# A change to a kernel

A Trainium2 kernel in raw Bass. Each change is traced through the code before it is run; then its result is given, and at the end why.

## The inputs

From the reference program:

~~~python
kernel_name = 'mk_decoder_preln_d1_seqx_r8_c6dde1'
~~~

The reference program's inputs, by name, type and shape:

~~~text
x: float32 [32, 64, 256]
ctx_1024: float32 [32, 64, 128]
fside_BxSx2_0: float32 [32, 64, 2]
L0_attn_Wq: float32 [256, 2048]
L0_attn_bq: float32 [2048]
L0_attn_Wk: float32 [256, 128]
L0_attn_bk: float32 [128]
L0_attn_Wv: float32 [256, 128]
L0_attn_bv: float32 [128]
L0_attn_Wo: float32 [2048, 256]
L0_attn_bo: float32 [256]
L0_xattn_Wq: float32 [256, 256]
L0_xattn_Wkv: float32 [128, 512]
L0_xattn_Wout: float32 [256, 256]
L0_xattn_bout: float32 [256]
L0_ffn_gate_w: float32 [16, 256]
L0_ffn_expert_up_w: float32 [16, 352, 256]
L0_ffn_expert_down_w: float32 [16, 256, 176]
L0_ffn_shared_up_w: float32 [704, 256]
L0_ffn_shared_down_w: float32 [256, 352]
~~~

## The kernel

This version passes the check below. Parts that the changes do not touch are left out, as marked.

~~~python
from contextlib import ExitStack
import concourse.bass as bass
from concourse import mybir
ALU = mybir.AluOpType
ACT = mybir.ActivationFunctionType
AX = mybir.AxisListType
F32 = mybir.dt.float32
BF16 = mybir.dt.bfloat16
I32 = mybir.dt.int32
U32 = mybir.dt.uint32
P = 128
D = 256
C2 = D // P
SEQ = 64
TOK = 2048
T = TOK // P
# ... lines 17 to 24 left out
REGION = TOK + P
ROW = D + 1 + E
PAD_TILE = E * REGION
INLOOP = T - 4
FT = T // 4
RING = 8
RT = (TOK * TOPK + E * (P - 1)) // P
RINGS = -(-RT // RING)
LAST = RT - (RINGS - 1) * RING
FULL = (RT - 2 * E + 1) // RING
ACC = TOK + P
EPS = 1e-5
XSCALE = float(HD) ** -0.5
ASCALE = 1.0 / 128.0
TWO_PI_HI = 6.28125
TWO_PI_LO = 6.283185307179586 - 6.28125
ROUND = 1.5 * 2.0 ** 23
PI_IN = 3.1415925
AHEAD = 3
def decoder_kernel(nc, x, ctxT, pos, wk, wv, bk, bv, wo, bo, xwq, xwk, xwv, xwout, xbout, gate, upw, downw,
                   supw, sdownw, identity, identity_b, head_mask, inject_rows, before, rope_freq, region_base, iota_e,
                   token_ids, pad_rows, tile_ids, ones_f, ones_b, out):
    with ExitStack() as ctx:
        def sb(name, shape, dt=F32):
            return ctx.enter_context(nc.sbuf_tensor(name, shape, dt))
        def sem(name):
            return ctx.enter_context(nc.semaphore(name))
        routed = nc.dram_tensor("routed", [PAD_TILE + P, ROW], F32).ap()
        acc = [nc.dram_tensor(f"acc{k}", [ACC, D], F32).ap() for k in range(2)]
        scores = ctx.enter_context(nc.psum_tensor("scores", [P, 2048], F32))
        B4, B5, B6, B7 = (ctx.enter_context(nc.psum_tensor(f"bank{k}", [P, 512], F32)) for k in range(4, 8))
        SB = [scores[:, 512 * k:512 * k + 512] for k in range(4)]
        ident = sb("ident", [P, P])
        hmask = sb("hmask", [P, 8])
        inj = sb("inj", [P, 512], BF16)
        tri = sb("tri", [P, P], BF16)
        ones = sb("ones", [P, P], BF16)
        identb = sb("identb", [P, P], BF16)
        onesf = sb("onesf", [P, 2 * E])
        base_e = sb("base_e", [P, E])
# ... lines 65 to 70 stand in the diff
        wv_s = sb("wv_s", [P, C2, P])
        bk_s = sb("bk_s", [P, 1])
        bv_s = sb("bv_s", [P, 1])
        wosum = sb("wosum", [P, D])
        bo_s = sb("bo_s", [P, D])
        xwq_s = sb("xwq_s", [P, C2, D])
        xwk_s = sb("xwk_s", [P, D])
        xwv_s = sb("xwv_s", [P, D])
        xwout_s = sb("xwout_s", [P, C2, D])
        xbout_s = sb("xbout_s", [P, D])
        gate_s = sb("gate_s", [P, C2, E])
        up_s = sb("up_s", [P, E, C2, 2 * INTER])
        down_s = sb("down_s", [HALF_I, E, 2, D])
        sup_s = sb("sup_s", [P, C2, 2, SIP])
        sdown_s = sb("sdown_s", [P, SC, D])
        xres = sb("xres", [P, T, D])
        xn3T_all = sb("xn3T_all", [P, T, D])
        cosq = sb("cosq", [P, 4, T])
        sinq = sb("sinq", [P, 4, T])
        nsin = sb("nsin", [P, 4, T])
        yspace = sb("yspace", [P, TOK])
        xspace = sb("xspace", [P, TOK])
        prob = sb("prob", [P, 2048])
        probT = sb("probT", [P, 16, P])
        ctxK = sb("ctxK", [P, P])
        ctxV = sb("ctxV", [P, P])
        st = [sb(f"st{k}", [P, 6]) for k in (1, 2)]
        ln = [(sb(f"mv{k}", [P, 2]), sb(f"lnv{k}", [P, 1]), sb(f"rs{k}", [P, 1]), sb(f"nt{k}", [P, 2]),
               sb(f"rstd{k}", [P, 1])) for k in (1, 2)]
        mv_x = sb("mv_x", [P, T, 2])
        lnv_x = sb("lnv_x", [P, T])
        rs_x = sb("rs_x", [P, T])
        nt_x = sb("nt_x", [P, 2, T])
        rstd_x = sb("rstd_x", [P, T])
        xn1 = sb("xn1", [P, D])
        xn1T = sb("xn1T", [P, D])
        xbo = sb("xbo", [P, D])
        kT1 = sb("kT1", [P, P])
        vT1 = sb("vT1", [P, P])
        u1 = sb("u1", [P, D])
# ... lines 111 to 160 left out
        sloti = [sb(f"sloti{k}", [P, TOPK], I32) for k in range(3)]
# ... lines 162 to 164 left out
        tail_i = sb("tail_i", [1, E], I32)
# ... lines 166 to 175 left out
        tabT = sb("tabT", [1, 2, P], I32)
# ... lines 177 to 181 left out
        xg = [(xspace, probT_flat)[k % 2][:, ROW * (k // 2):ROW * (k // 2) + ROW] for k in range(RING)]
# ... lines 183 to 190 left out
        S = {name: sem(name) for name in (
            "aT_ev aTp_done a_done acc_zeroed agg0 agg1 agg2 angle_step av_done bn0 bn1 bn2 c1_in "
            "ctxK_in ctxV_in cw_done dn_done eidf_done eidx_done fin_add fin_step gate_done inj_done kT1_ev "
# ... lines 194 to 200 left out
            "v_done vblk_ev vblk_set w1_in w2_in wo0_in wo1_in wosum_step fold_bias wout_done wrec_done "
            "ws_step x0_in x1_done x2_done xTp_done xbo_done xbout_done xgT_ev xn1T_ev xn1Tp_done xn1_done "
            "xn2T_ev xn2Tp_done xn2_done xn3T_ev xn3Tp_done xn3_done xs_done xw_in y_done zero_set ").split()}
        S.update({f"xg_in{k}": sem(f"xg_in{k}") for k in range(RING)})
        S.update({f"added{k}": sem(f"added{k}") for k in range(2)})
        S.update({f"fin{q}_in{k}": sem(f"fin{q}_in{k}") for q in range(2) for k in range(4)})
        def ln_of(k, t):
            if k:
                return [buf[:] for buf in ln[k - 1]]
            return mv_x[:, t, :], lnv_x[:, t:t + 1], rs_x[:, t:t + 1], nt_x[:, :, t], rstd_x[:, t:t + 1]
        def tile_of(buf, t):
            return buf[:, bass.ds(t, 1), :].rearrange("p a d -> p (a d)")
        def hold(eng, count, k=0):
            if isinstance(count, int):
                return count
            eng.reg_add(spare[eng.engine, k], count, 0)
            return spare[eng.engine, k]
        def past_wait(eng):
            eng.wait_ge(S["zero_set"], 5)
        EARLY, LATE = (RT - 2) % 2, (RT - 1) % 2
        def fin_part(k, q):
            if q == EARLY:
                return xn3T_all[:, FT * k:FT * (k + 1), :]
            return (yspace, prob)[k // 2][:].rearrange("p (t d) -> p t d", d=D)[:, FT * (k % 2):FT * (k % 2) + FT, :]
        def first(t):
            return isinstance(t, int) and t == 0
        def early(n):
            return n - 4 if 4 <= n < T else None
        def more(n):
            return not isinstance(n, int) or n + 1 < T
        def gate_bank(t):
            return B7 if t == INLOOP else SB[0]
        def lift_bank(t):
            return B5 if t == INLOOP else SB[1]
        def down_bank(t):
            return B5 if t <= INLOOP else SB[2]
        def loop1(eng, body, ends=T):
            for n in range(ends):
                body(n, lambda k, n=n: 0 <= n - k < T)
        pos_rows = xn3T_all[0:2 * T, 0, 0:P]
        angle, turns, rest = (xn3T_all[:, k, 0:4 * T].rearrange("p (c t) -> p c t", t=T) for k in (1, 2, 3))
        def heads_last(w):
            return w.rearrange("p (r f m) -> p f r m", r=4, f=2, m=32)
# ... lines 244 to 258 stand in the diff
            sp.dma_start(xres[:, 2:T, :], x[2 * P:TOK, :].rearrange("(t p) d -> p t d", p=P)).then_inc(S["c1_in"], 16)
            sp.dma_start(xwv_s[:], xwv).then_inc(S["xw_in"], 16)
            sp.dma_start(xbout_s[:], xbout.partition_broadcast(P)).then_inc(S["xw_in"], 16)
            for dst, src in ((inj, inject_rows), (tri, before), (ones, ones_b), (identb, identity_b), (onesf, ones_f[:, 0:2 * E]),
                             (base_e, region_base), (iota, iota_e), (tokid, token_ids), (tileid, tile_ids), (pad, pad_rows)):
                sp.dma_start(dst[:], src).then_inc(S["c1_in"], 16)
            sp.dma_start(xwout_s[:], xwout.rearrange("(c p) n -> p c n", p=P)).then_inc(S["xw_in"], 16)
            sp.dma_start(gate_s[:], gate.rearrange("(c p) n -> p c n", p=P)).then_inc(S["xw_in"], 16)
            def step(n, live):
                if live(0) and not first(n):
                    sp.wait_ge(S["kp_done"], n)
                    sp.dma_start(ctxK[:], ctxT[:, bass.ds(n * P, P)]).then_inc(S["ctxK_in"], 16)
                if live(1):
                    if not first(n - 1):
                        sp.wait_ge(S["v_done"], n - 1)
                    sp.dma_start(ctxV[:], ctxT[:, bass.ds((n - 1) * P, P)]).then_inc(S["ctxV_in"], 16)
                if n == 1:
                    sp.dma_start(sup_s[:], supw).then_inc(S["sw_in"], 16)
                    sp.dma_start(sdown_s[:], sdownw.rearrange("(c p) n -> p c n", p=P)).then_inc(S["sw_in"], 16)
                if live(3):
                    d = n - 3
                    if first(d):
                        sp.wait_ge(S["zero_set"], 5)
                    for a in acc:
                        sp.dma_start(a[bass.ds(d * P, P), :], zeros[:]).then_inc(S["acc_zeroed"], 16)
                    sp.dma_start(up_s[:, bass.ds(d, 1), :, :].rearrange("p a c n -> p (a c n)"),
                                 upw[:, bass.ds(d, 1), :, :].rearrange("p a c n -> p (a c n)")).then_inc(S["rw_in"], 16)
                    sp.dma_start(down_s[:, bass.ds(d, 1), :, :].rearrange("p a c n -> p (a c n)"),
                                 downw[:, bass.ds(d, 1), :, :].rearrange("p a c n -> p (a c n)")).then_inc(S["rw_in"], 16)
            loop1(sp, step, T + AHEAD)
            for a in acc:
                sp.dma_start(a[TOK:ACC, :], zeros[:]).then_inc(S["acc_zeroed"], 16)
            sp.dma_start(routed[PAD_TILE:PAD_TILE + P, :], pad[:]).then_inc(S["pads_done"], 16)
            sp.wait_ge(S["tab_done"], 1)
            for k in range(3):
                sp.wait_ge(S[f"scattered{k}"], (T + 2 - k) // 3 * 16 * TOPK)
            for k in range(RING):
                row = sp.value_load(tabT[0:1, 0, k:k + 1], min_val=0, max_val=PAD_TILE)
                sp.dma_start(xg[k], routed[bass.ds(row, P), :]).then_inc(S[f"xg_in{k}"], 16)
            sp.wait_ge(S["tail_done"], 1)
            def next_rows(g, k):
                sp.wait_ge(S[f"added{k % 2}"], g * 16 * (RING // 2) - 16 * (RING // 2 - 1 - k // 2))
                row = sp.value_load(tabT[0:1, 0, bass.ds(g * RING + k, 1)], min_val=0, max_val=PAD_TILE)
                sp.dma_start(xg[k], routed[bass.ds(row, P), :]).then_inc(S[f"xg_in{k}"], 16)
            def pad_region(e):
                end = sp.value_load(tail_i[0:1, e:e + 1], min_val=e * REGION, max_val=e * REGION + TOK)
                sp.dma_start(routed[bass.ds(end, P), :], pad[:]).then_inc(S["pads_done"], 16)
            for e in range(E):
                next_rows(1 + e // RING, e % RING)
                pad_region(e)
            with sp.Fori(1 + E // RING, FULL) as g:
                for k in range(RING):
                    next_rows(g, k)
            sp.wait_ge(S["pads_done"], 16 * (E + 1))
            with sp.Fori(FULL, RINGS - 1) as g:
                for k in range(RING):
                    next_rows(g, k)
            for k in range(LAST):
                next_rows(RINGS - 1, k)
# ... lines 318 to 324 stand in the diff
                sp.dma_start(out[FT * P * k:FT * P * (k + 1), :].rearrange("(t p) d -> p t d", p=P),
                             xres[:, FT * k:FT * (k + 1), :]).then_inc(S["out_done"], 16)
            sp.wait_ge(S["out_done"], 64)
        @block.gpsimd
        def _(pool):
            pool.memset(zeros[:], 0.0).then_inc(S["zero_set"], 1)
            pool.memset(p1[:], 0.0).then_inc(S["zero_set"], 1)
            pool.memset(mstack[:], 0.0).then_inc(S["zero_set"], 1)
            pool.memset(macc[:], 0.0).then_inc(S["zero_set"], 1)
            pool.memset(gmax[:], -1.0).then_inc(S["zero_set"], 1)
            pool.memset(vblk[:], 0.0).then_inc(S["vblk_set"], 1)
            pool.wait_ge(S["vblk_set"], 1)
# ... lines 337 to 343 stand in the diff
            def next_xbo(t):
                if not first(t):
                    pool.wait_ge(S["x1_done"], t)
                pool.tensor_tensor(xbo[:], tile_of(xres, t), bo_s[:], op=ALU.add).then_inc(S["xbo_done"], 1)
            def next_xbout(t):
                pool.wait_ge(S["x1_done"], t + 1)
                if first(t):
                    pool.wait_ge(S["xw_in"], 80)
# ... lines 352 to 360 stand in the diff
                pool.wait_ge(S["tok_done"], t + 1)
                pool.wait_ge(S["cw_done"], t + 1)
                pool.wait_ge(S["slots_done"], t + 1)
                for k in range(TOPK):
                    pool.indirect_dma_start(routed, bass.IndirectOffsetOnAxis(ap=sloti[t % 3][:, k:k + 1], axis=0),
                                            xrow[t % 3], None).then_inc(S[f"scattered{t % 3}"], 16)
            pool.wait_ge(S["bo2_done"], 1)
            next_xbo(0)
            def step(n, live):
                b, d = n - 1, n - 3
                if live(4):
                    scatter(n - 4)
# ... lines 373 to 378 stand in the diff
                if live(3):
                    token(d)
                pool.wait_ge(S["ks_done"], n + 1)
                pool.tensor_tensor(kr[:], kr[:], ks[:], op=ALU.add).then_inc(S["ksum_done"], 1)
            loop1(pool, step)
            scatter(T - 4)
            next_xbout(T - 1)
            token(T - 3)
            token(T - 2)
            token(T - 1)
            scatter(T - 3)
            scatter(T - 2)
# ... lines 391 to 404 stand in the diff
                for k in range(RING):
                    add(g * RING + k, k, g * 16 * (RING // 2) + 16 * (k // 2))
            for k in range(LAST):
                g = RINGS - 1
                add(g * RING + k, k, g * 16 * (RING // 2) + 16 * (k // 2))
        @block.scalar
        def _(act):
            act.dma_start(ident[:], identity).then_inc(S["pos_in"], 16)
            for c in range(2):
                act.dma_start(pos_rows[T * c:T * c + T, :], pos[4 * c, :].rearrange("(t p) -> t p", p=P)).then_inc(S["pos_in"], 16)
            act.dma_start(prob[:].rearrange("p (h n) -> p h n", n=D),
# ... lines 416 to 421 stand in the diff
                act.wait_ge(S[LN[k]["agg"]], t + 1)
                act.activation(lnv[:], mv[:, 1:2], ACT.Ln, bias=EPS).then_inc(S[LN[k]["lnv"]], 1)
                act.wait_ge(S[LN[k]["lnv"]], t + 1)
                act.activation(rs[:], lnv[:], ACT.Exp, scale=-0.5).then_inc(S[LN[k]["rs0"]], 1)
            def rsqrt_rest():
                act.wait_ge(S["agg0"], T)
                act.activation(lnv_x[:, 4:T], mv_x[:, 4:T, 1], ACT.Ln, bias=EPS).then_inc(S["lnv0"], 1)
                act.wait_ge(S["lnv0"], 5)
                act.activation(rs_x[:, 4:T], lnv_x[:, 4:T], ACT.Exp, scale=-0.5).then_inc(S["rs00"], 1)
            def next_xn1T(t):
                act.wait_ge(S["xn1Tp_done"], t + 1)
                act.activation(xn1T[:], B4[:, 0:D], ACT.Copy).then_inc(S["xn1T_ev"], 1)
            def next_u(t):
                act.wait_ge(S["u_done"], t + 1)
                act.activation(u1[:], B4[:, D:2 * D], ACT.Copy).then_inc(S["u_ev"], 1)
            def next_qkv(t):
                if first(t):
                    act.wait_ge(S["qkv1_done"], 1)
                else:
                    act.wait_ge(S["u_done"], t + 1)
                act.activation(kT1[:], B4[:, 0:P], ACT.Identity, bias=bk_s[:]).then_inc(S["kT1_ev"], 1)
                act.activation(vT1[:], B4[:, P:2 * P], ACT.Identity, bias=bv_s[:]).then_inc(S["vT1_ev"], 1)
                if first(t):
                    act.wait_ge(S["fold_step"], 1)
                    act.activation(wvT[:], SB[2][:, 0:D], ACT.Copy).then_inc(S["fold_step"], 1)
                else:
                    next_u(t)
            rsqrt(0, 0)
            act.preload_act_table_set("silu_and_others")
            next_xn1T(0)
            act.wait_ge(S["angle_step"], 7)
            act.activation(rest, angle, ACT.Abs).then_inc(S["table_step"], 1)
            act.activation(sinq[:], angle, ACT.Sin).then_inc(S["table_step"], 1)
            act.activation(nsin[:], angle, ACT.Sin, scale=-1.0).then_inc(S["table_step"], 1)
            act.wait_ge(S["table_step"], 1)
            act.activation(cosq[:], rest, ACT.Sin, scale=-1.0, bias=1.5707963267948966).then_inc(S["table_step"], 1)
            act.preload_act_table_set("natural_log_exp_and_others")
            act.wait_ge(S["w1_in"], 64)
            next_qkv(0)
            def probabilities(t, h):
                act.wait_ge(S["inj_done"], 2 * t + 1 + h)
                if h == 0 and not first(t):
                    act.wait_ge(S["av_done"], t)
                if first(t):
# ... lines 466 to 468 left out
            def shared_silu(t):
                act.wait_ge(S["supg_done"], t + 1)
                if not first(t):
                    act.wait_ge(S["saT_done"], t)
                act.activation(sg, gate_bank(t)[:, 0:SIP], ACT.Silu).then_inc(S["sg_done"], 1)
            def values(t):
                act.wait_ge(S["v_done"], t + 1)
                if first(t):
                    act.wait_ge(S["vblk_set"], 3)
# ... lines 478 to 490 left out
            def rotated_keys(t):
                act.wait_ge(S["kTp_done"], t + 1)
                if first(t):
                    act.wait_ge(S["vblk_set"], 4)
# ... lines 495 to 500 left out
            def rotated_queries(t):
                act.wait_ge(S["qTp_done"], t + 1)
                if not first(t):
# ... lines 504 to 511 left out
            def step(n, live):
# ... lines 513 to 519 left out
                if live(0):
                    for h in range(2):
                        r = slice(SEQ * h, SEQ * h + SEQ)
                        if h == 0:
                            act.wait_ge(S["nmx1_done"], a + 1)
                            if not first(a):
# ... lines 526 to 539 left out
                if first(a):
# ... lines 541 to 549 left out
                if first(a):
# ... lines 551 to 609 left out
        def _(dve):
# ... lines 611 to 613 left out
            def ln_stats(k, t):
                dve.bn_stats(st[k - 1][:] if k else st_x[:, t, :], tile_of(xres, t)).then_inc(S[LN[k]["bn"]], 1)
            def ln_step1(k, t):
                mv, _, rs, ntm, _ = ln_of(k, t)
                dve.wait_ge(S[LN[k]["rs0"]], t + 1)
                dve.tensor_scalar(ntm[:, 0:1], mv[:, 1:2], EPS, rs[:], ALU.add, ALU.mult).then_inc(S[LN[k]["nt"]], 1)
            def ln_step2(k, t):
                _, _, rs, ntm, _ = ln_of(k, t)
                dve.wait_ge(S[LN[k]["nt"]], 2 * t + 1)
                dve.tensor_scalar(ntm[:, 1:2], ntm[:, 0:1], rs[:], -0.5, ALU.mult, ALU.mult).then_inc(S[LN[k]["nt"]], 1)
            def ln_step3(k, t):
                _, _, rs, ntm, rstd = ln_of(k, t)
                dve.wait_ge(S[LN[k]["nt"]], 2 * t + 2)
                dve.tensor_scalar(rstd[:], ntm[:, 1:2], 1.5, rs[:], ALU.add, ALU.mult).then_inc(S[LN[k]["rstd"]], 1)
            def ln_step4(k, t, dst, name):
                mv, _, _, _, rstd = ln_of(k, t)
                dve.wait_ge(S[LN[k]["rstd"]], t + 1 if k else min(t + 1, 5))
                dve.tensor_scalar(dst[:], tile_of(xres, t), mv[:, 0:1], rstd[:], ALU.subtract, ALU.mult).then_inc(S[name], 1)
            dve.wait_ge(S["zero_set"], 5)
            dve.wait_ge(S["x0_in"], 16)
# ... lines 634 to 641 left out
            for f, w in enumerate((1.0, 0.01)):
                turn(dve.tensor_scalar(angle.rearrange("p (c f) t -> p c f t", f=2)[:, :, f, :],
                                       SB[3][:, 0:2 * T].rearrange("p (c t) -> p c t", t=T), w, None, ALU.mult))
            turn(dve.tensor_scalar(turns, angle, 1.0 / 6.283185307179586, ROUND, ALU.mult, ALU.add))
            turn(dve.tensor_scalar(turns, turns, ROUND, None, ALU.subtract))
            turn(dve.scalar_tensor_tensor(rest, turns, -TWO_PI_HI, angle, ALU.mult, ALU.add))
            turn(dve.scalar_tensor_tensor(angle, turns, -TWO_PI_LO, rest, ALU.mult, ALU.add))
# ... lines 649 to 653 left out
            def half_sum(h, buf):
                dve.wait_ge(S[f"wo{h}_in"], 16)
                for k, w in enumerate((1024, 512, D)):
                    if k:
                        dve.wait_ge(S["wosum_step"], 3 * h + k)
                    dve.tensor_tensor(buf[:, 0:w], buf[:, 0:w], buf[:, w:2 * w], op=ALU.add).then_inc(S["wosum_step"], 1)
# ... lines 660 to 668 left out
            def ln_rest():
                var, rs, nt0, nt1 = mv_x[:, 4:T, 1], rs_x[:, 4:T], nt_x[:, 0, 4:T], nt_x[:, 1, 4:T]
                dve.wait_ge(S["rs00"], 5)
                dve.scalar_tensor_tensor(nt0, var, EPS, rs, ALU.add, ALU.mult).then_inc(S["nt0"], 1)
                dve.wait_ge(S["nt0"], 9)
                dve.scalar_tensor_tensor(nt1, nt0, -0.5, rs, ALU.mult, ALU.mult).then_inc(S["nt0"], 1)
                dve.wait_ge(S["nt0"], 10)
                dve.scalar_tensor_tensor(rstd_x[:, 4:T], nt1, 1.5, rs, ALU.add, ALU.mult).then_inc(S["rstd0"], 1)
# ... lines 677 to 696 left out
            def groups_mask(d):
                after(d, 5)
                dve.tensor_tensor(gm[:], ghot[:, 0, :], ghot[:, 1, :], op=ALU.add).then_inc(S["r_step"], 1)
            def masked(d):
                after(d, 6)
                dve.tensor_tensor(msc[:].rearrange("p (g e) -> p g e", g=GROUPS), lex[:].rearrange("p (g e) -> p g e", g=GROUPS),
                                  gm[:, :, None].to_broadcast([P, GROUPS, E // GROUPS]), op=ALU.mult).then_inc(S["r_step"], 1)
# ... lines 704 to 719 left out
            def weigh_experts(d, c=None):
# ... lines 721 to 725 left out
                dve.scalar_tensor_tensor(wsum1[:], lsum[:], 1e-20, wsum[:], ALU.mult, ALU.add).then_inc(S["r_step"], 1)
# ... lines 727 to 732 left out
                dve.tensor_reduce(self32[:], ehot[:].rearrange("p k e -> p e k"), AX.X, ALU.add).then_inc(S["r_step"], 1)
# ... lines 734 to 738 left out
                dve.tensor_tensor(msel[:], msc[:], self32[:], op=ALU.mult).then_inc(S["msel_done"], 1)
# ... lines 740 to 743 left out
                dve.tensor_scalar(xrow[d % 3][:, D + 1:ROW], msel[:], wrec[:], None, ALU.mult).then_inc(S["cw_done"], 1)
            def slots_products(d):
                dve.wait_ge(S["slotE_done"], d + 1)
                dve.tensor_tensor(slot4[:], ehot[:], slotE[:, None, :].to_broadcast([P, TOPK, E]), op=ALU.mult) \
# ... lines 748 to 754 left out
            def shared_product(t):
                dve.wait_ge(S["sg_done"], t + 1)
                dve.wait_ge(S["supu_done"], t + 1)
                if not first(t):
                    dve.wait_ge(S["sdn_done"], t)
                dve.tensor_tensor(saT, sg, lift_bank(t)[:, 0:SIP], op=ALU.mult).then_inc(S["saT_done"], 1)
            def shared_sum(t):
                dve.wait_ge(S["sdn_done"], t + 1)
                dve.tensor_tensor(tile_of(xres, t), down_bank(t)[:, 0:D], tile_of(xres, t), op=ALU.add).then_inc(S["xs_done"], 1)
# ... lines 764 to 772 left out
            def count(d):
                dve.wait_ge(S["pre_done"], d + 1)
                dve.tensor_tensor(macc[:], macc[:], self32[:], op=ALU.add).then_inc(S["macc_done"], 1)
            def positions(d):
                dve.wait_ge(S["pre_done"], d + 1)
                dve.tensor_tensor(slotE[:], B7[:, 0:E], base_e[:], op=ALU.add).then_inc(S["slotE_done"], 1)
# ... lines 779 to 784 left out
            def divided(c):
                dve.wait_ge(S["avT_step"], 3 * c + 2)
                dve.wait_ge(S["qsum_done"], min(c + 2, T))
                dve.tensor_tensor(o2.rearrange("p (b h d) -> p b h d", h=2, d=HD),
                                  avT[:, :, 0:16].rearrange("p b (h d) -> p b h d", d=HD),
                                  rden[:, :, :, None].to_broadcast([P, 16, 2, HD]), op=ALU.mult).then_inc(S["avT_step"], 1)
            def turned_back(c):
                dve.wait_ge(S["avT_step"], 3 * c + 3)
                if not first(c):
# ... lines 794 to 800 left out
            def exponential_sum(a):
                dve.wait_ge(S["p1_done"], 2 * a + 2)
                if not first(a):
                    dve.wait_ge(S["x1_done"], a)
                dve.reciprocal(rsum1[:], sum1[:]).then_inc(S["rsum1_done"], 1)
            def queries_sum(b):
                dve.wait_ge(S["qs_done"], b + 1)
                dve.tensor_tensor(qs[:], qr[:], qs[:], op=ALU.add).then_inc(S["qsum_done"], 1)
            def best_and_rotated(n, a, b, c, d):
                cosine, odd, even = rope(B6, qr, qs, b, "qs_done")
                if more(n) and not first(d):
# ... lines 812 to 827 left out
                if first(d):
                    ln_rest()
                    normalised(0, n + 1)
                divided(c)
                if early(n) is not None:
                    shared_product(early(n))
                turned_back(c)
            def cross_out(c):
                dve.wait_ge(S["wout_done"], c + 1)
                dve.wait_ge(S["xbout_done"], c + 1)
                dve.tensor_tensor(tile_of(xres, c), B6[:, 0:D], xbout1[c % 2][:], op=ALU.add).then_inc(S["x2_done"], 1)
            def maxima_high(b):
                dve.wait_ge(S["max_done"], 2 * b + 2)
                dve.tensor_scalar(mstack[:, :, 0:8], mS[:], -1.0, None, ALU.mult).then_inc(S["mhi_done"], 1)
            def maxima_low(b):
                dve.wait_ge(S["mhi_done"], b + 1)
                dve.scalar_tensor_tensor(mstack[:, :, 8:16], mS[:], -1.0, mstack[:, :, 0:8], ALU.mult, ALU.subtract) \
                    .then_inc(S["mlo_done"], 1)
            def top_values(d):
                after(d, 7)
                dve.max(etop[:], msc[:]).then_inc(S["r_step"], 1)
            def top_experts(d):
                after(d, 8)
                dve.max_index(eidx[:], etop[:], msc[:]).then_inc(S["eidx_done"], 1)
                dve.reduce_sum(wsum[:], etop[:, 0:TOPK], AX.X).then_inc(S["ws_step"], 1)
            def gate_in(c):
                dve.wait_ge(S["xn3Tp_done"], c + 1)
                dve.tensor_copy(tile_of(xn3T_all, c), B6[:, 0:D]).then_inc(S["xn3T_ev"], 1)
            def step(n, live):
                a, b, c, d = n, n - 1, n - 2, n - 3
                if live(0):
                    dve.wait_ge(S["s1_done"], a + 1)
                    for h in range(2):
                        r = slice(SEQ * h, SEQ * h + SEQ)
                        dve.reduce_max(mx1[r, :], B5[r, r], AX.X).then_inc(S["mx1_done"], 1)
                if live(0):
                    dve.wait_ge(S["mx1_done"], 2 * a + 2)
                    dve.tensor_scalar(nmx1[:], mx1[:], -ASCALE, None, ALU.mult).then_inc(S["nmx1_done"], 1)
                if live(3):
                    gate_shift(d)
                if live(4):
                    slots(n - 4)
# ... lines 870 to 875 stand in the diff
                    dve.tensor_tensor(wosum[:], prob[:, 0:D], probT_flat[:, 0:D], op=ALU.add).then_inc(S["wosum_step"], 1)
                if live(3):
                    best_and_rotated(n, a, b, c, d)
                else:
                    if live(1):
                        dve.wait_ge(S["q_done"], b + 1)
                        for part in rope(B6, qr, qs, b, "qs_done"):
                            part()
                        queries_sum(b)
                    exponential_sum(a)
                    ln_step1(0, n + 1)
                    ln_step2(0, n + 1)
                    ln_step3(0, n + 1)
                    ln_step4(0, n + 1, xn1, "xn1_done")
                    if n == 2:
# ... lines 891 to 897 stand in the diff
                    dve.wait_ge(S["xbo_done"], a + 1)
                    dve.wait_ge(S["rsum1_done"], a + 1)
                    dve.scalar_tensor_tensor(tile_of(xres, a), B7[:, 0:D], rsum1[:], xbo[:], ALU.mult, ALU.add) \
                        .then_inc(S["x1_done"], 1)
                if live(1):
                    maxima(b, 0)
                if early(n) is not None:
                    shared_sum(early(n))
                if live(1):
                    maxima(b, 1)
                if live(2):
                    cross_out(c)
                if live(1):
                    maxima_high(b)
                if live(2):
                    dve.wait_ge(S["x2_done"], c + 1)
                    ln_stats(2, c)
                if live(1):
                    maxima_low(b)
                if live(2):
                    ln_aggregate(2, c)
                if live(0):
                    dve.wait_ge(S["x1_done"], a + 1)
                    ln_stats(1, a)
                if live(3):
                    top_values(d)
                if live(0):
                    ln_aggregate(1, a)
                if live(3):
                    top_experts(d)
                if live(3):
                    weigh_experts(d, c)
                elif live(2):
                    ln_step1(2, c)
                    ln_step2(2, c)
                    ln_step3(2, c)
                    normalised(2, c)
                if live(0):
                    ln_step1(1, a)
                    dve.wait_ge(S["kp_done"], a + 1)
                    if first(a):
# ... lines 939 to 954 left out
            def rope(bank, r, s_, t, s_name):
                of = lambda x: x.rearrange("p (g a e) -> p g a e", a=4, e=2)
                tab = lambda x: x[:, None, :, t].to_broadcast([P, HEADS, 4])
                def cosine():
                    dve.tensor_tensor(of(r[:]), of(bank[:, 0:D]), cosq[:, None, :, t, None].to_broadcast([P, HEADS, 4, 2]), op=ALU.mult)
                def odd():
                    dve.tensor_tensor(of(s_[:])[:, :, :, 0], of(bank[:, 0:D])[:, :, :, 1], tab(nsin), op=ALU.mult)
                def even():
                    dve.tensor_tensor(of(s_[:])[:, :, :, 1], of(bank[:, 0:D])[:, :, :, 0], tab(sinq), op=ALU.mult).then_inc(S[s_name], 1)
# ... lines 964 to 1020 left out
            dve.tensor_scalar(cfl[:], cnt[:], 1.0 / P, -(P - 1.0) / (2 * P), ALU.mult, ALU.add)
            then(dve.tensor_scalar(cpad[:], cnt[:], 1.0 / P, (P - 1.0) / (2 * P), ALU.mult, ALU.add))
            dve.tensor_scalar(cfl[:], cfl[:], ROUND, None, ALU.add)
            then(dve.tensor_scalar(cpad[:], cpad[:], ROUND, None, ALU.add))
# ... lines 1025 to 1029 left out
            dve.tensor_scalar(jump[:, 0:E], fl1[:, 0:E], -1.0, float(REGION // P), ALU.mult, ALU.add)
            then(dve.tensor_tensor_scan(tend[:], onesf[:], nt[:], 0.0, ALU.mult, ALU.add))
            dve.scalar_tensor_tensor(jump[:, E:2 * E], fl1[:, 1:E + 1], float(REGION // P), ce[:], ALU.add, ALU.subtract)
            then(dve.tensor_scalar(past[:], tend[:], tileid[:], None, ALU.is_le))
            dve.scalar_tensor_tensor(jump[:, E - 1:E], fl1[:, 0:1], -float(E * REGION // P), jump[:, E - 1:E], ALU.add, ALU.add)
            then(dve.reduce_sum(tcols[:, 2:3], past[:], AX.X))
            dve.tensor_scalar(tcols[:, 1:2], tcols[:, 2:3], float(E), -float(E), ALU.is_ge, ALU.mult)
            then(dve.tensor_tensor(rowt[:], past[:], jump[:], op=ALU.mult))
            dve.tensor_tensor(tcols[:, 1:2], tcols[:, 2:3], tcols[:, 1:2], op=ALU.add)
            then(dve.reduce_sum(tcols[:, 3:4], rowt[:], AX.X))
            dve.tensor_scalar(tcols[:, 1:2], tcols[:, 1:2], E - 1.0, None, ALU.min)
            then(dve.tensor_scalar(tcols[:, 0:1], tcols[:, 3:4], tileid[:], float(P), ALU.add, ALU.mult))
# ... lines 1042 to 1044 left out
            then(dve.tensor_tensor(tail_f[:], cnt[0:1, :], base_e[0:1, :], op=ALU.add))
# ... lines 1046 to 1051 left out
            def gated(t):
                dve.wait_ge(S["sil_done"], t + 1)
                dve.tensor_tensor(act_, sil, SB[0][:, INTER:2 * INTER], op=ALU.mult).then_inc(S["a_done"], 1)
            def weighted(t, k):
                e = dve.value_load(tabT[0:1, 1, bass.ds(t, 1)], min_val=0, max_val=E - 1)
                dve.wait_ge(S["dn_done"], t + 1)
                dve.tensor_scalar(y[k], SB[1 + 2 * (k % 2)][:, 0:D], xg[k][:, bass.ds(e + (D + 1), 1)], None, ALU.mult).then_inc(S["y_done"], 1)
# ... lines 1059 to 1070 left out
            for q, name in ((EARLY, "fin_step"), (LATE, "fin_add")):
                for k in range(4):
# ... lines 1073 to 1075 left out
                    part = xres[:, FT * k:FT * (k + 1), :]
                    dve.tensor_tensor(part, part, fin_part(k, q), op=ALU.add).then_inc(S[name], 1)
        @block.tensor
        def _(pe):
# ... lines 1080 to 1138 left out
            def next_qkv(t):
                if first(t):
# ... lines 1141 to 1145 left out
                if first(t):
# ... lines 1147 to 1156 left out
            def shared_gate(t):
                pe.wait_ge(S["xn3T_ev"], t + 1)
                if not first(t):
                    pe.wait_ge(S["sg_done"], t)
                shared_half(t, 0, gate_bank(t), "supg_done")
            def shared_lift(t):
                if not first(t):
                    pe.wait_ge(S["saT_done"], t)
                shared_half(t, 1, lift_bank(t), "supu_done")
            def shared_down(t):
                pe.wait_ge(S["saT_done"], t + 1)
                if not first(t):
# ... lines 1169 to 1202 left out
            def step(n, live):
                a, b, c, d = n, n - 1, n - 2, n - 3
                if live(0):
# ... lines 1206 to 1209 left out
                    elif not first(a):
                        pe.wait_ge(S["p1T_ev"], a)
                    pe.matmul(B5[:, 0:P], vT1[:], kT1[:], start=True, stop=True).then_inc(S["s1_done"], 1)
                    if first(a):
# ... lines 1214 to 1225 left out
                if live(1):
                    if first(b):
# ... lines 1228 to 1232 left out
                    elif not first(b):
                        pe.wait_ge(S["mT_ev"], b)
                    transpose2(B6, xn2).then_inc(S["xn2Tp_done"], 1)
                    if live(3) and not first(d):
# ... lines 1237 to 1244 left out
                if early(n) is not None:
                    if first(early(n)):
# ... lines 1247 to 1257 left out
                if live(0):
                    if first(a):
                        pe.wait_ge(S["fold_step"], 4)
                        next_u(0)
                    pe.wait_ge(S["p1T_ev"], a + 1)
                    pe.wait_ge(S["u_ev"], a + 1)
                    if live(1):
                        pe.wait_ge(S["kblk_done"], 4 * a)
                    pe.matmul(B7[:, 0:D], p1T[:], u1[:], start=True, stop=True).then_inc(S["pr1_done"], 1)
                if live(1):
                    pe.wait_ge(S["qT_ev"], b + 1)
                    pe.wait_ge(S["kblk_done"], 4 * b + 4)
                    if not first(b):
                        pe.wait_ge(S["prob_done"], 2 * b)
                    if early(n) is not None:
                        pe.wait_ge(S["saT_done"], early(n) + 1)
                    scores_of().then_inc(S["s_done"], 1)
                if early(n) is not None:
                    pe.wait_ge(S["p1T_ev"], min(n + 1, T))
                    if not live(0):
                        pe.wait_ge(S["vblk_ev"], 4 * b)
                    shared_down(early(n))
                if live(2):
                    pe.wait_ge(S["o2T_ev"], c + 1)
                    if live(1):
                        pe.wait_ge(S["qT_ev"], b + 1)
                    else:
                        pe.wait_ge(S["lsh_done"], d + 1)
                    cross_project()
                if more(n):
                    if live(2):
                        pe.wait_ge(S["o2T_ev"], c + 1)
                    else:
                        pe.wait_ge(S["u_ev"], a + 1)
                    next_xn1T(a + 1)
                if live(1):
                    pe.wait_ge(S["ctxV_in"], 16 * (b + 1))
                    if early(n) is not None:
                        pe.wait_ge(S["xs_done"], early(n) + 1)
                    if live(2):
                        pe.wait_ge(S["av_done"], c + 1)
                    values()
                if live(0):
# ... lines 1301 to 1307 stand in the diff
                    turned_scores_of().then_inc(S["turned_done"], 1)
                    pe.wait_ge(S["mlo_done"], b + 1)
                    if live(2):
                        pe.wait_ge(S["x2_done"], c + 1)
                    maxima_T()
                if more(n):
                    next_qkv(a + 1)
                if live(1):
                    pe.wait_ge(S["mT_ev"], b + 1)
                    for half in range(2):
                        less_maxima(half).then_inc(S["inj_done"], 1)
                if live(2):
                    pe.wait_ge(S["xn3_done"], c + 1)
                    if live(1):
                        pe.wait_ge(S["mT_ev"], b + 1)
                    transpose2(B6, xrow[c % 3]).then_inc(S["xn3Tp_done"], 1)
                if live(3):
                    pe.wait_ge(S["sel_done"], d + 1)
                    if not first(d):
                        pe.wait_ge(S["macc_done"], d)
                    pe.wait_ge(S["ks_done"], min(n + 1, T))
                    places(d)
            next_xn1T(0)
            next_qkv(0)
            loop1(pe, step)
            L = T - 1
            pe.wait_ge(S["xn3T_ev"], L - 1)
            gate_of(L - 2)
            pe.wait_ge(S["prob_done"], 2 * L - 1)
            pe.wait_ge(S["vblk_ev"], 4 * L)
            pe.wait_ge(S["o2T_ev"], L - 1)
            av(0)
            pe.wait_ge(S["ctxV_in"], 16 * T)
            pe.wait_ge(S["xs_done"], L - 3)
            values()
            pe.wait_ge(S["slotE_done"], L - 2)
            rotated_keys(L)
            pe.wait_ge(S["xn2_done"], T)
            pe.wait_ge(S["lsh_done"], L - 1)
            transpose2(B6, xn2).then_inc(S["xn2Tp_done"], 1)
            pe.wait_ge(S["prob_done"], 2 * L)
# ... lines 1349 to 1412 left out
            def expert(t):
                return pe.value_load(tabT[0:1, 1, bass.ds(t, 1)], min_val=0, max_val=E - 1)
            def rows_in(t, k, g):
                pe.wait_ge(S[f"xg_in{k}"], (g + 1) * 16)
                transpose2(B4, xg[k]).then_inc(S["xTp_done"], 1)
            def up(t, e):
                pe.wait_ge(S["xgT_ev"], t + 1)
                for h in range(C2):
                    last = pe.matmul(SB[0][:, 0:2 * INTER], xgT[:, h * P:h * P + P],
                                     up_s[:, bass.ds(e, 1), h, :].rearrange("p a n -> p (a n)"), start=h == 0, stop=h == 1)
                last.then_inc(S["up_done"], 1)
            def down(t, k, e):
# ... lines 1425 to 1427 left out
                for h in range(2):
                    last = pe.matmul(SB[1 + 2 * (k % 2)][:, 0:D], aT[:, h, :], down_s[:, bass.ds(e, 1), h, :].rearrange("p a n -> p (a n)"),
# ... lines 1430 to 1459 left out
def kernel(**inputs):
# ... lines 1461 to 1479 left out
    arrays = {
        "x": a["x"].reshape(TOK, D),
        "ctxT": a["ctx_1024"].reshape(TOK, CTX).T,
        "pos": a["fside_BxSx2_0"].reshape(TOK, 2).T[(part % HD) // 4],
        "wk": a["L0_attn_Wk"], "wv": a["L0_attn_Wv"], "bk": a["L0_attn_bk"], "bv": a["L0_attn_bv"],
        "wo": a["L0_attn_Wo"], "bo": a["L0_attn_bo"],
        "xwq": swapped(a["L0_xattn_Wq"]).reshape(2, C2, P, D).transpose(2, 1, 0, 3),
        "xwk": swapped(wkv[:, :D]), "xwv": wkv[:, D:], "xwout": a["L0_xattn_Wout"], "xbout": a["L0_xattn_bout"], "gate": a["L0_ffn_gate_w"].T,
# ... lines 1488 to 1493 left out
        "head_mask": ((part // HD % 8)[:, None] == np.arange(8)[None]).astype(f),
# ... lines 1495 to 1505 left out
    arrays["pad_rows"].view(np.int32)[:, D] = TOK + part
# ... lines 1507 to 1512 left out
    args["out"] = nc.dram_tensor("out_0", (TOK, D), mb.dt.float32, kind="ExternalOutput").ap()
# ... lines 1514 to 1516 left out
~~~

## The check

Each version is built for the chip and then run in the instruction-level simulator with its race detector on. The run must end, and the outputs must be finite and agree with the reference within bounds. A version can fail by a data race, a semaphore race, a deadlock, NaN or inf, wrong values, a read of memory that it has not written, or a refusal by the build. The simulator fills memory that was never written with NaN and refuses most reads of bytes that still belong to an earlier tile.

## Change 1, to the kernel above

~~~diff
--- before.py
+++ after.py
@@ -65,6 +65,7 @@
         iota = sb("iota", [P, E])
         tokid = sb("tokid", [P, T], I32)
         tileid = sb("tileid", [P, 1])
+        tokbase = sb("tokbase", [P, 1])
         pad = sb("pad", [P, ROW])
         zeros = sb("zeros", [P, D])
         wk_s = sb("wk_s", [P, C2, P])
@@ -244,15 +245,11 @@
         LN = [{what: f"{what}{k}" for what in ("bn", "agg", "lnv", "rs0", "nt", "rstd")} for k in range(3)]
         @block.sync
         def _(sp):
-            sp.dma_start(xres[:, 0:2, :], x[0:2 * P, :].rearrange("(t p) d -> p t d", p=P)).then_inc(S["x0_in"], 16)
+            sp.dma_start(xres[:, 0, :], x[0:P, :]).then_inc(S["x0_in"], 16)
             sp.dma_start(wk_s[:], wk.rearrange("(c p) n -> p c n", p=P)).then_inc(S["w1_in"], 16)
             sp.dma_start(wv_s[:], wv.rearrange("(c p) n -> p c n", p=P)).then_inc(S["w1_in"], 16)
             sp.dma_start(bk_s[:], bk.rearrange("(p a) -> p a", a=1)).then_inc(S["w1_in"], 16)
             sp.dma_start(bv_s[:], bv.rearrange("(p a) -> p a", a=1)).then_inc(S["w1_in"], 16)
-            sp.dma_start(bo_s[:], bo.partition_broadcast(P)).then_inc(S["w2_in"], 16)
-            sp.dma_start(hmask[:], head_mask).then_inc(S["w2_in"], 16)
-            sp.dma_start(xwk_s[:], xwk[0, :, :]).then_inc(S["w2_in"], 16)
-            sp.dma_start(ctxK[:], ctxT[:, 0:P]).then_inc(S["ctxK_in"], 16)
             sp.wait_ge(S["wo0_in"], 16)
             sp.wait_ge(S["wo1_in"], 16)
             sp.dma_start(xwq_s[:], xwq[:, :, 0, :]).then_inc(S["xw_in"], 16)
@@ -318,7 +315,7 @@
             for q in (EARLY, LATE):
                 sp.wait_ge(S[f"added{q}"], 16 * ((RT + 1 - q) // 2))
                 for k in range(4):
-                    sp.dma_start(fin_part(k, q), acc[q][FT * P * k:FT * P * (k + 1), :].rearrange("(t p) d -> p t d", p=P)) \
+                    sp.dma_start(fin_part(k, q), acc[q][0:TOK, :].rearrange("(p t) d -> p t d", t=T)[:, FT * k:FT * (k + 1), :]) \
                         .then_inc(S[f"fin{q}_in{k}"], 16)
             for k in range(4):
                 sp.wait_ge(S["fin_add"], k + 1)
@@ -337,7 +334,7 @@
             for hp in range(2):
                 pool.memset(vblk[64 * hp:64 * hp + 64, :, :, 16 + hp:17 + hp], 1.0).then_inc(S["vblk_set"], 1)
             pool.wait_ge(S["vblk_set"], 3)
-            pool.wait_ge(S["w2_in"], 48)
+            pool.wait_ge(S["w2_in"], 64)
             pool.tensor_tensor(hmask4[:], hmask[:, 0:4], hmask[:, 4:8], op=ALU.add).then_inc(S["vblk_set"], 1)
             pool.wait_ge(S["vblk_set"], 4)
             pool.wait_ge(S["x0_in"], 16)
@@ -352,9 +349,15 @@
                 if t >= 2:
                     pool.wait_ge(S["x2_done"], t - 1)
                 pool.tensor_tensor(xbout1[t % 2][:], tile_of(xres, t), xbout_s[:], op=ALU.add).then_inc(S["xbout_done"], 1)
+            def token_rows():
+                pool.tensor_scalar(tokbase[:], tileid[:], T - 1.0 / P, None, ALU.mult).then_inc(S["vblk_set"], 1)
+                pool.wait_ge(S["vblk_set"], 5)
+                pool.tensor_scalar(tokid[:], tokid[:], 1.0 / P, tokbase[:], ALU.mult, ALU.add).then_inc(S["vblk_set"], 1)
             def token(t):
                 if t >= 3:
                     pool.wait_ge(S[f"scattered{t % 3}"], t // 3 * 16 * TOPK)
+                if first(t):
+                    pool.wait_ge(S["vblk_set"], 6)
                 pool.tensor_copy(xrow[t % 3][:, D:D + 1].bitcast(I32), tokid[:, t:t + 1]).then_inc(S["tok_done"], 1)
             def scatter(t):
                 pool.wait_ge(S["xn3_done"], t + 1)
@@ -373,6 +376,7 @@
                 if more(n):
                     if first(n - 1):
                         pool.wait_ge(S["c1_in"], 176)
+                        token_rows()
                     next_xbo(n + 1)
                 if live(1):
                     next_xbout(b)
@@ -391,14 +395,15 @@
             scatter(T - 1)
             pool.wait_ge(S["acc_zeroed"], 32 * (ACC // P))
             def add(t, k, seen):
+                q = k % 2
                 made = hold(pool, t + 1)
                 before_it = None if seen is None else hold(pool, seen, 1)
                 past_wait(pool)
                 pool.wait_ge(S["y_done"], made)
                 if before_it is not None:
-                    pool.wait_ge(S[f"added{k % 2}"], before_it)
-                pool.indirect_dma_start(acc[k % 2], bass.IndirectOffsetOnAxis(ap=xg[k][:, D:D + 1].bitcast(I32), axis=0),
-                                        y[k], None, compute_op=ALU.add).then_inc(S[f"added{k % 2}"], 16)
+                    pool.wait_ge(S[f"added{q}"], before_it)
+                pool.indirect_dma_start(acc[q], bass.IndirectOffsetOnAxis(ap=xg[k][:, D:D + 1].bitcast(I32), axis=0),
+                                        y[k], None, compute_op=ALU.add).then_inc(S[f"added{q}"], 16)
             for k in range(RING):
                 add(k, k, None if k < 2 else 16 * (k // 2))
             with pool.Fori(1, RINGS - 1) as g:
@@ -416,6 +421,11 @@
                           wo.rearrange("(h d) n -> d h n", d=P)[:, 0:8, :]).then_inc(S["wo0_in"], 16)
             act.dma_start(probT[:].rearrange("p c q -> p (c q)").rearrange("p (h n) -> p h n", n=D),
                           wo.rearrange("(h d) n -> d h n", d=P)[:, 8:16, :]).then_inc(S["wo1_in"], 16)
+            act.dma_start(bo_s[:], bo.partition_broadcast(P)).then_inc(S["w2_in"], 16)
+            act.dma_start(hmask[:], head_mask).then_inc(S["w2_in"], 16)
+            act.dma_start(xwk_s[:], xwk[0, :, :]).then_inc(S["w2_in"], 16)
+            act.dma_start(ctxK[:], ctxT[:, 0:P]).then_inc(S["ctxK_in"], 16)
+            act.dma_start(xres[:, 1, :], x[P:2 * P, :]).then_inc(S["w2_in"], 16)
             act.preload_act_table_set("natural_log_exp_and_others")
             def rsqrt(k, t):
                 mv, lnv, rs, _, _ = ln_of(k, t)
@@ -870,6 +880,7 @@
                 if live(4):
                     count(n - 4)
                 if n == 0:
+                    dve.wait_ge(S["w2_in"], 64)
                     stats_of((1,))
                     half_sum(1, probT_flat)
                     dve.wait_ge(S["wosum_step"], 6)
@@ -891,7 +902,7 @@
                         weighted_sum(c)
                 if first(a):
                     dve.wait_ge(S["fold_bias"], 1)
-                    dve.wait_ge(S["w2_in"], 48)
+                    dve.wait_ge(S["w2_in"], 64)
                     dve.tensor_tensor(bo_s[:], SB[1][:, 0:D], bo_s[:], op=ALU.add).then_inc(S["bo2_done"], 1)
                 if live(0):
                     dve.wait_ge(S["pr1_done"], a + 1)
@@ -1301,7 +1312,7 @@
                     pe.wait_ge(S["ctxK_in"], 16 * (a + 1))
                     pe.wait_ge(S["x1_done"], a + 1)
                     if first(a):
-                        pe.wait_ge(S["w2_in"], 48)
+                        pe.wait_ge(S["w2_in"], 64)
                     pe.matmul(B7[:, 0:D], ctxK[:], heads_last(xwk_s[:]), start=True, stop=True).then_inc(S["kp_done"], 1)
                 if live(1):
                     pe.wait_ge(S["max_done"], 2 * b + 2)
~~~

### Trace

Step 1. The hunks in order.
- New SBUF buffer `tokbase` [P, 1] fp32.
- SP now loads only `xres[:, 0, :]` on `x0_in`. Its loads of `bo_s`, `hmask`, `xwk_s` and `ctxK` are removed.
- The final reads of `acc[q]` use row p*T + t instead of t*P + p, into the same `fin_part`.
- The Pool wait on `w2_in` goes from 48 to 64.
- New Pool helper `token_rows` rewrites `tokid` in place and raises `vblk_set`. `token(0)` waits for `vblk_set` 6.
- Pool calls `token_rows` at n = 1, after `c1_in` 176.
- `add` names k % 2 as `q`.
- ACT issues the four removed loads and `xres[:, 1, :]`. Four of these raise `w2_in` and one raises `ctxK_in`.
- DVE gains a `w2_in` 64 wait at n = 0. The DVE bias wait and the PE wait become 64.

Step 2. The `w2_in` count. The increments are `bo_s` 16, `hmask` 32, `xwk_s` 48 and `xres[:, 1, :]` 64. Could 64 be met without all four having landed? The Trainium skill's page on DMA says that a transfer contributes 16 in total and that partial values prove nothing. Since 64 is the sum of all four, only full completion meets it. The old 48 would have been unsafe, and each printed wait on this semaphore is now 64: Pool before `hmask4`, DVE at n = 0, DVE at the bias, and PE before `kp_done`. Lines 1080 to 1138 and some others are left out, so no claim is made about them.

Step 3. Who reads tile 1 of `xres` before it lands? `x0_in` no longer covers it. DVE waits for `x0_in` 16 and then runs left-out lines 634 to 641. The printed loop calls `stats_of((1,))` at n = 0, and the new `dve.wait_ge(S["w2_in"], 64)` stands directly before it. `ln_step4(0, n + 1, xn1, "xn1_done")` at n = 0 reads tile 1 later on DVE, behind the same wait. On Pool, `next_xbo(0)` reads tile 0 after `x0_in`. At n = 0 `next_xbo(1)` reads tile 1, and Pool passed `w2_in` 64 before `hmask4`. At n = 1 `next_xbout(0)` reads tile 0. The remaining load writes `xres[:, 2:T, :]`, which overlaps neither single-tile load. Every printed reader of tile 1 is covered.

Step 4. Can the new early waits close a cycle? ACT issues its loads before its first `rsqrt`, and no `wait_ge` stands between the identity load and the last new load. These DMAs need nothing from DVE, Pool or PE. SP waits for `wo0_in` and `wo1_in`, which ACT issued earlier without a wait. The DVE wait at n = 0 is therefore always met, as is Pool's.

Step 5. `ctxK` and `ctxK_in` now have two issuers. The first load is on ACT and the second on SP at n = 1. Could the SP load overwrite `ctxK` early, or mix increments? SP does `sp.wait_ge(S["kp_done"], n)` with n = 1. PE raises `kp_done` only after `pe.wait_ge(S["ctxK_in"], 16 * (a + 1))`, which is 16 at a = 0. The full 16 of the ACT load thus precedes the SP issue. At n = 2 the chain repeats with 32, and at n = 15 `ctxK_in` reaches 256. There is no moment with two of these DMAs in flight, so no wait can be met by a mixture.

Step 6. The order of the other moved data. `bo_s` is read and written by DVE after `w2_in` 64, and Pool reads it after `bo2_done` 1. `xwk_s` is read by PE after 64. `hmask` is read by Pool after 64. The ACT readers behind `vblk_set` 4 sit behind Pool's `hmask4`. All keep a writer before the first printed read.

Step 7. Values of `token_rows`. `tileid` enters `past` and `(tcols + tileid) * P` as the tile number of a partition, so it holds p. The token column was the row used for `acc`, and the old final read took row t*128 + p, so `tokid[p, t]` = 128t + p; the host line for it is left out. First op: p * (16 - 1/128) = 2047p/128. 2047 * 127 is below 2^24, so this is exact in fp32. Second op: (128t + p)/128 + 16p - p/128 = 16p + t. For p = 0, t = 0 it is 0. For p = 5, t = 3 it is 3.0390625 + 79.9609375 = 83. For p = 127, t = 15 it is 15.9921875 + 2031.0078125 = 2047. All are whole numbers, so the rounding mode of the int32 write does not matter.

Step 8. Is the operation legal on Pool? Both operands are in SBUF, the scalar is a [P, 1] fp32 pointer, and the immediate is fp32. The Vector page states conversion of integer streams to fp32, and the GPSIMD page says that the ordinary elementwise path computes in fp32. The exact integer path is named only for a `TENSOR_TENSOR` add, so 1/P is not truncated to zero. In place, input and output patterns are identical, element by element. The Trainium skill does not give a rule against int32 input with an fp32 scalar here, so some risk is left in the builder.

Step 9. Order around `tokid` and `vblk_set`. `c1_in` receives 11 transfers: the `xres` rest and ten constants, which make 176. Both `tokid` and `tileid` have landed. `vblk_set` stands at 4 by then. The first op makes 5, `pool.wait_ge(S["vblk_set"], 5)` orders the read of `tokbase`, and the second makes 6. `token(0)` at n = 3 waits for 6, and `token(1)` and later run behind it on Pool. The ACT waits for 3 and 4 are thresholds on a rising count raised by one engine, so the two further increments cannot meet them early.

Step 10. Does the new row order agree end to end? `token(t)` copies `tokid[:, t]` to column D of `xrow`, `scatter` carries it to `routed`, and `add` uses it as the row of `acc[q]`. The token in partition p of tile t now goes to row 16p + t. The final read `"(p t) d -> p t d", t=T` sliced at 4k to 4k + 4 puts row 16p + t at [p, t - 4k]. For k = 3, p = 127, the last is row 2047. It is added to `xres[:, FT * k:FT * (k + 1), :]` at the same p and t. The output store keeps t*P + p, which is how x was loaded. Padding rows hold TOK + part and stay in 2048 to 2175. The map is one to one, so no index repeats that did not before.

Step 11. Zeroing and completion. `acc` is zeroed over all 17 blocks, and Pool waits for `32 * (ACC // P)` = 544 before adding. Each final read now spans rows of each of the first 16 blocks, but SP waits for the whole of `added{q}` first, so no add can be pending. The loads still write [P, 4, D] each, so the shapes match. The name `q` in `add` changes no semaphore.

Step 12. Weighing. No fault follows from the printed lines. The riskiest new access is the read of tile 1 at n = 0, and `dve.wait_ge(S["w2_in"], 64)` closes it. Next comes the int32 rewrite of `tokid`, closed by the exact arithmetic and `vblk_set` 6. What doubt is left lies in left-out readers and in builder acceptance of the mixed-type Pool op. The forecast is that the version will pass.

Verdict before the run: it passes the check (chance of passing: 87 in 100).

### Result

The version passed the check. It also gave the right result on a Trainium2 chip.

## Why change 1 passed

A near version failed with a semaphore race:

~~~text
SemaphoreRace: Activation (I-1899) increments semaphore 217:x0_in from 16 to 32 and is not ordered after DVE (I-2973)'s wait for it >= 16, which can be met by SP (I-52) (incremented it to 16) and also by this update: on hardware the wait may pass after either.
~~~

From that version to this one:

~~~diff
--- before.py
+++ after.py
@@ -335,5 +335,5 @@
                 pool.memset(vblk[64 * hp:64 * hp + 64, :, :, 16 + hp:17 + hp], 1.0).then_inc(S["vblk_set"], 1)
             pool.wait_ge(S["vblk_set"], 3)
-            pool.wait_ge(S["w2_in"], 48)
+            pool.wait_ge(S["w2_in"], 64)
             pool.tensor_tensor(hmask4[:], hmask[:, 0:4], hmask[:, 4:8], op=ALU.add).then_inc(S["vblk_set"], 1)
             pool.wait_ge(S["vblk_set"], 4)
@@ -375,6 +375,4 @@
                     scatter(n - 4)
                 if more(n):
-                    if first(n):
-                        pool.wait_ge(S["x0_in"], 32)
                     if first(n - 1):
                         pool.wait_ge(S["c1_in"], 176)
@@ -428,5 +426,5 @@
             act.dma_start(xwk_s[:], xwk[0, :, :]).then_inc(S["w2_in"], 16)
             act.dma_start(ctxK[:], ctxT[:, 0:P]).then_inc(S["ctxK_in"], 16)
-            act.dma_start(xres[:, 1, :], x[P:2 * P, :]).then_inc(S["x0_in"], 16)
+            act.dma_start(xres[:, 1, :], x[P:2 * P, :]).then_inc(S["w2_in"], 16)
             act.preload_act_table_set("natural_log_exp_and_others")
             def rsqrt(k, t):
@@ -883,5 +881,5 @@
                     count(n - 4)
                 if n == 0:
-                    dve.wait_ge(S["x0_in"], 32)
+                    dve.wait_ge(S["w2_in"], 64)
                     stats_of((1,))
                     half_sum(1, probT_flat)
@@ -905,5 +903,5 @@
                 if first(a):
                     dve.wait_ge(S["fold_bias"], 1)
-                    dve.wait_ge(S["w2_in"], 48)
+                    dve.wait_ge(S["w2_in"], 64)
                     dve.tensor_tensor(bo_s[:], SB[1][:, 0:D], bo_s[:], op=ALU.add).then_inc(S["bo2_done"], 1)
                 if live(0):
@@ -1315,5 +1313,5 @@
                     pe.wait_ge(S["x1_done"], a + 1)
                     if first(a):
-                        pe.wait_ge(S["w2_in"], 48)
+                        pe.wait_ge(S["w2_in"], 64)
                     pe.matmul(B7[:, 0:D], ctxK[:], heads_last(xwk_s[:]), start=True, stop=True).then_inc(S["kp_done"], 1)
                 if live(1):
~~~

The easiest place to break was the split of the first x load. Tile 1 of `xres` now arrives by its own DMA from ACT, while SP loads tile 0 on `x0_in`. The early waits `dve.wait_ge(S["x0_in"], 16)` and `pool.wait_ge(S["x0_in"], 16)` are sound only if SP's load alone can bring that semaphore to 16.

The near version put `.then_inc(S["x0_in"], 16)` on ACT's load as well. The message names the result: the Activation increment from 16 to 32 is not ordered after DVE's wait for 16, which SP's or ACT's update can meet. If ACT's landed first, DVE could read tile 0 before its data.

In this version `act.dma_start(xres[:, 1, :], x[P:2 * P, :]).then_inc(S["w2_in"], 16)` leaves `x0_in` with one printed source. `w2_in` collects four transfers, 64 in all, and every printed wait on it asks for 64, so no partial mixture meets one. DVE's wait for 64 stands before `stats_of((1,))`, and Pool's stands before `hmask4`, ahead of `next_xbo(1)`. The rule on mixed increments comes from the message; the DMA page says the same of transfers sharing one semaphore.

The trace in hindsight. The forecast was right. Steps 2 and 3 decided it: 4 * 16 = 64, all printed `w2_in` waits ask for 64, and tile 1 is read only behind them. Neither step asked whether `x0_in` had kept a single source, which is the near version's fault; step 3 says only "`x0_in` no longer covers it". Recounted: 2047 * 127 = 259969, below 2^24; 15.9921875 + 2031.0078125 = 2047; `c1_in` 11 * 16 = 176; 32 * 17 = 544. Step 7 rested on left-out host data for `tokid`, and step 8 left the mixed-type Pool op open; the pass and the chip run settle both for this kernel. Step 6's remark on ACT readers behind `vblk_set` 4 rests on left-out lines.

To carry over. When one load is split over two issuing engines, check that no semaphore with a wait below its total gets increments from both unless the later one is ordered after that wait, as `kp_done` orders the second `ctxK_in` load, or after the increments that the wait counts; otherwise give the second load a semaphore whose every wait asks for the full sum, and raise all those waits together.
